# A change to a kernel

A Trainium2 kernel in raw Bass. Each change is traced through the code before it is run; then its result is given, and at the end why.

## The inputs

From the reference program:

~~~python
kernel_name = 'mk_decoder_preln_d1_seqx_r8_d90bc3'
~~~

The reference program's inputs, by name, type and shape:

~~~text
x: float32 [64, 64, 128]
ctx_1024: float32 [64, 64, 128]
L0_attn_W_DQ: float32 [128, 32]
L0_attn_b_DQ: float32 [32]
L0_attn_W_UQ: float32 [32, 1024]
L0_attn_b_UQ: float32 [1024]
L0_attn_W_DKV: float32 [128, 32]
L0_attn_b_DKV: float32 [32]
L0_attn_W_UK: float32 [32, 1024]
L0_attn_b_UK: float32 [1024]
L0_attn_W_UV: float32 [32, 1024]
L0_attn_b_UV: float32 [1024]
L0_attn_W_QR: float32 [32, 256]
L0_attn_b_QR: float32 [256]
L0_attn_W_KR: float32 [128, 32]
L0_attn_b_KR: float32 [32]
L0_attn_W_O: float32 [1024, 128]
L0_attn_b_O: float32 [128]
L0_xattn_Wg: float32 [128, 8]
L0_xattn_bg: float32 [8]
L0_xattn_W1: float32 [8, 128, 512]
L0_xattn_b1: float32 [8, 512]
L0_xattn_W2: float32 [8, 512, 128]
L0_xattn_b2: float32 [8, 128]
L0_ffn_gate_w: float32 [32, 128]
L0_ffn_gate_bias: float32 [32]
L0_ffn_w_gate: float32 [32, 64, 128]
L0_ffn_w_up: float32 [32, 64, 128]
L0_ffn_w_down: float32 [32, 128, 64]
L0_ffn_sh_gate: float32 [128, 128]
L0_ffn_sh_up: float32 [128, 128]
L0_ffn_sh_down: float32 [128, 128]
~~~

## The kernel

This version passes the check below. Parts that the changes do not touch are left out, as marked.

~~~python
import math
from contextlib import ExitStack
import concourse.bass as bass
from concourse import mybir
F32 = mybir.dt.float32
F32R = mybir.dt.float32r
ALU = mybir.AluOpType
ACT = mybir.ActivationFunctionType
AX = mybir.AxisListType
ds = bass.ds
P = 128
T, D = 4096, 128
NT = T // P
ST = 512
NS = T // ST
TPS = ST // P
S = 64
SPT = P // S
H, DK, DC, DR = 8, 128, 32, 32
QR = DC + 1
KV = DC + DR
KS = 3 * DC + 2
KLOW = slice(2 * DC, KS - 1)
E1, F1 = 8, 512
FB = F1 // P
# ... lines 26 to 29 left out
GR, GE, TOPG = 8, 4, 4
NG = NC2 // 4 * 3 + 1
NP = 4
DEPTH = 6
RAWS = 4
SCALE2 = 2.5
EPS = 1e-5
SM_SCALE = 1.0 / math.sqrt(DK + DR)
HUGE = 1e30
LAG = (4, 3)
HLAG = (1, 1)
NB = (4, 6)
RB = 3
GATE_BANKS = ((0, 1, 4, 5), (0, 1))
SLOTS = (dict(accS=4, tp=6, x2=7, trstd=10, txn=13, txT_ps=15, txT=16, lg=17, sc=19,
# ... lines 45 to 47 left out
def since(p, buffers, chunks):
    if p >= buffers:
        return buffers
    before = max(q for q in range(chunks) if q % buffers == p % buffers)
    return p + chunks - before
class Chain:
    def __init__(self, eng, sem, per=0):
        self.eng, self.sem, self.per, self.base, self.k = eng, sem, per, 0, 0
    def round(self, j):
        self.base, self.k = j * self.per, 0
    def done(self, ins):
        self.k += 1
        ins.then_inc(self.sem, 1)
        self.eng.wait_ge(self.sem, self.base + self.k)
    def end(self):
        assert self.k == self.per, (self.k, self.per)
def decoder_kernel(nc, x, ctx_in, W_DQ, b_DQ, W_UQ, b_UQ, W_DKV, b_DKV, W_UK, b_UK, W_UV, b_UV, W_QR, b_QR,
                   W_KR, b_KR, W_O, b_O, Wg, bg, W1, b1, W2, b2, gate_w, gate_bias, w_gate, w_up, w_down,
                   sh_gate, sh_up, sh_down, out):
    def tiles(ap):
        return ap.rearrange("b s d -> (b s) d").rearrange("(t p) d -> p t d", p=P)
    def row(ap):
        return ap.rearrange("(o n) -> o n", o=1)
    def col(ap):
        return ap.rearrange("(n o) -> n o", o=1)
    x_v, out_v, ctx_v = tiles(x), tiles(out), tiles(ctx_in)
    with ExitStack() as stack:
        def allocator(st):
            return lambda name, shape, dt=F32: st.enter_context(nc.sbuf_tensor(name, shape, dt))
        sb = allocator(stack)
        bank = [stack.enter_context(nc.psum_tensor(f"bank{i}", [P, 512], F32)) for i in range(8)]
# ... lines 79 to 89 left out
        before = sb("before", [P, GR, GR])
# ... lines 91 to 99 left out
        with ExitStack() as outer:
            sb = allocator(outer)
            GA = sb("GA", [P, H, KS], F32R)
            GB = sb("GB", [KV + 2, H, KS], F32R)
# ... lines 104 to 108 left out
            bkv = sb("bkv", [2 * KV, 1])
            cqz = sb("cqz", [KS, 2, TPS, SPT, P], F32R)
            kvB = sb("kvB", [KV + 2, 2, ST], F32R)
            vh, vl = (sb(n, [P, 2, TPS * SPT, 2, 2, DC], F32R) for n in ("vh", "vl"))
            lgt, pick, pick2 = (sb(n, [P, NT, E1]) for n in ("lgt", "pick", "pick2"))
            best, key, wsum = (sb(n, [P, NT, 1]) for n in ("best", "key", "wsum"))
# ... lines 115 to 141 left out
            with ExitStack() as st:
# ... lines 143 to 146 left out
                kvS = a("kvS", [2 * KV, 2, ST], F32R)
                ckvD = a("ckvD", [DC, TPS * SPT, 2, S])
                kF = a("kF", [KS, 2, ST])
                kst = a("kst", [KS, 2, H, P], F32R)
                smax = a("smax", [P, NP, H, 1])
                sm = a("sm", [P, NP, H * S])
                rden = a("rden", [P, NP, H, 1])
                ph, pl = (a(n, [P, H * S], F32R) for n in ("ph", "pl"))
# ... lines 155 to 176 left out
        def hidden(k, part, p):
            b = p % NB[k]
            if k == 0:
                return hidden1[part][:, b, :]
            return (W2h, W2l)[part][:, b * FB:(b + 1) * FB, :].rearrange("p b d -> p (b d)")
        def gate_bank(k, p):
            return bank[GATE_BANKS[k][p % len(GATE_BANKS[k])]]
        def sem(name):
            return stack.enter_context(nc.semaphore(name))
# ... lines 186 to 201 left out
        A = {n: sem("at_" + n) for n in (
            "xn xb xnT_ps xnh xnl cq_ps cqh cq kv_ps kvh kv v_ps vh v k_ps kh kl kvB s_ps sm exp p pT_ps ph pl "
            "u_ps uh ul o_ps x1 mvs max sum rden").split()}
        F = [{n: sem(f"f{k}_{n}") for n in (
            "up gate bc act m1 t hh hl dn acc accS tp x2 pstat prstd pxn pxT_ps fxh fxl chl c_ps cT chain tchain "
            "tstat trstd txn txT_ps txT lg sc").split()} for k in (1, 2)]
        s_out = sem("out_done")
        N_SMALL = 16 * (4 + 3 + 1 + 2 + 3 + 4 + 2 + 6)
        NCH = (NC1, NC2)
        def f2_dst(g):
            if g < NG - 1:
                hi, lo = ((Gh, Gl), (Uh, Ul), (Dh, Dl))[g // 4]
                c = g % 4 * 4
                return [(hi[:, c:c + 4, :], lo[:, c:c + 4, :], slice(0, 4))]
            return [(hi[:, NP2:NC2, :], lo[:, NP2:NC2, :], slice(n, n + 1))
                    for n, (hi, lo) in enumerate(((Gh, Gl), (Uh, Ul), (Dh, Dl)))]
        def f2_bank(g):
            return bank[6 + g % 2][:, :].rearrange("p (a b) -> p a b", a=4)
        def apart(dve):
            dve.memset(spare[:, :], 0.0)
        def supertile(n, s):
            return (n - s) // TPS + s // TPS if isinstance(n, int) else pair_of[0] * 2 + s // TPS
        pair_of = [None]
        def tokens(ap, b):
            return ap.rearrange("p (k b s) -> p k b s", b=SPT, s=S)[:, :, b, :]
        def attention(eng, slot, head_stage, slot_rest, after=None, at_end=None, reads_head=False,
                      early_head=False):
            tiles = 2 * TPS
            mr_parity = lambda s: (1 + (s - 1) // TPS) % 2
            def body(j, first=False, last=False):
                pair_of[0] = j
                for s in range(tiles):
                    n = j * tiles + s
                    live = lambda n, back: not (first and s < back)
                    ahead = not (last and s >= TPS)
                    m = 2 * j + 1 + s // TPS
                    if reads_head:
# ... lines 239 to 241 left out
                        if has and early:
                            head_stage(mr, mr_parity(s), stage)
                        slot(n, s, live, None)
                        if has and not early:
                            head_stage(mr, mr_parity(s), stage)
                        slot_rest(n, s, live, None)
                    else:
                        m = m if ahead else None
                        slot(n, s, live, m)
                        if ahead and s % TPS < TPS - 1:
                            head_stage(m, (1 + s // TPS) % 2, s % TPS)
                        slot_rest(n, s, live, m if s % TPS == TPS - 1 else None)
                        if ahead and s % TPS == TPS - 1:
                            head_stage(m, (1 + s // TPS) % 2, s % TPS)
# ... lines 256 to 270 left out
            def load_ctx(i):
                sp.dma_start(cst[:, i % 2, :, :], ctx_v[:, i * TPS:(i + 1) * TPS, :]).then_inc(s_ctx[i % 2], 16)
            def load_raw(g):
                w, e = (w_gate, w_up, w_down)[g // 4], slice(g % 4 * 8, g % 4 * 8 + 8)
                if g < 8:
                    dst, src = raw[:, g % RAWS, :, :], w[e].rearrange("e i h -> (e i) h").rearrange(
                        "(j p) h -> p j h", p=P)
                else:
                    dst = raw[:, g % RAWS, :, :].rearrange("p b h -> p (b h)").rearrange("p (e i) -> p e i", e=8)
                    src = w[e].rearrange("e h i -> h e i")
                sp.dma_start(dst, src).then_inc(s_raw[g % RAWS], 16)
# ... lines 282 to 318 left out
        def _(pool):
            ch = Chain(pool, s_pchain)
            def split(high, low, src):
                ch.done(pool.tensor_scalar(high, src, 1.0, 0.0, ALU.mult, ALU.add))
                return pool.tensor_tensor(low, src, high.bitcast(F32), ALU.subtract)
# ... lines 324 to 358 left out
            def split_w(n):
                pool.wait_ge(s_stage[n % 2], 16 * (n // 2 + 1))
                wh, wl = (W1h, W1l) if n < E1 else (W2h, W2l)
                c = n % E1 * FB
                split(wh[:, c:c + FB, :].rearrange("p b d -> p (b d)"), wl[:, c:c + FB, :].rearrange("p b d -> p (b d)"),
                      stage[:, n % 2, :]).then_inc(s_split, 1)
            pool.wait_ge(s_obias, 1)
            def add_obias(m):
                pool.wait_ge(A["xn"], m + 1)
                xs = x_all[:, ds(m * TPS, TPS), :]
                pool.tensor_tensor(xs, xs, obias[:, :].unsqueeze(1).to_broadcast([P, TPS, D]), ALU.add)\
                    .then_inc(A["xb"], 1)
                pool.wait_ge(A["xb"], m + 1)
            def low_keys(n, s, half):
                pool.wait_ge(A["kh"], 2 * n + half + 1)
                at = kst[KLOW, s % 2, 4 * half:4 * half + 4, :].rearrange("p h t -> p (h t)")
                pool.tensor_tensor(at, kF[KLOW, half, :], at.bitcast(F32), ALU.subtract).then_inc(A["kl"], 1)
                pool.wait_ge(A["kl"], 2 * n + half + 1)
            def copy_kv(m, q):
                pool.wait_ge(A["kvh"], m + 1)
                kv = kvS[0:KV, q, :].bitcast(F32)
                pool.tensor_tensor(kvB[0:KV, q, :], kv, one[0:KV, :].to_broadcast([KV, ST]), ALU.mult).then_inc(A["kvB"], 1)
                pool.wait_ge(A["kvB"], m + 1)
# ... lines 382 to 394 left out
            def normalise_p(n, s):
                pool.wait_ge(A["rden"], n + 1)
                at = sm[:, s % NP, :].rearrange("p (h t) -> p h t", h=H)
                pool.tensor_tensor(at, at, rden[:, s % NP, :, :].to_broadcast([P, H, S]), ALU.mult)\
                    .then_inc(A["p"], 1)
                pool.wait_ge(A["p"], n + 1)
# ... lines 401 to 406 left out
            def rstd(f, stat, name, mv, j):
                pool.wait_ge(f[stat], j + 1)
                pool.tensor_tensor(mv[:, :, 1], mv[:, :, 1], meps[:, :], ALU.add).then_inc(f[name], 1)
                pool.wait_ge(f[name], 2 * j + 1)
                pool.tensor_tensor(mv[:, :, 1], mv[:, :, 1], mhalf[:, 0:TPS], ALU.pow).then_inc(f[name], 1)
# ... lines 412 to 416 left out
                def body(i, first=False, last=False):
                    for p in range(chunks):
                        if k == 0 and first and p % FB == 0:
                            split_w(E1 + p // FB)
                        if k == 0 and not first and p == slots["trstd"]:
                            rstd(f, "tstat", "trstd", mvt, i - 1)
                        if not last and p == slots["prstd"]:
                            rstd(f, "pstat", "prstd", mvp, i + 1)
                        pool.wait_ge(f["hh"], i * chunks + p + 1)
                        pool.tensor_tensor(hidden(k, 1, p), t_s[:, p % RB, :], hidden(k, 0, p).bitcast(F32),
                                           ALU.subtract).then_inc(f["hl"], 1)
# ... lines 428 to 435 left out
        def _(act):
            def copy(dst, src):
                return act.activation(dst, src, ACT.Copy)
            for dst, b in ((wq_a, b_UQ), (wk_a, b_UK), (wv_a, b_UV)):
                act.dma_start(dst[DC:QR, :, :], b.rearrange("(o h k) -> o h k", o=1, h=H)).then_inc(s_small, 16)
            wkv_v = wkv_f[:, :].rearrange("p (r k) -> p r k", r=2)
            small = [(wdq_f[:, :].rearrange("p (r c) -> p r c", r=3), W_DQ.unsqueeze(1).to_broadcast([P, 3, DC])),
                     (wkv_v[:, :, 0:DC], W_DKV.unsqueeze(1).to_broadcast([P, 2, DC])),
                     (wkv_v[:, :, DC:KV], W_KR.unsqueeze(1).to_broadcast([P, 2, DR]))]
            small += [(bq[r * DC:(r + 1) * DC, :], col(b_DQ)) for r in range(3)]
            small += [(bkv[r * KV:r * KV + DC, :], col(b_DKV)) for r in range(2)]
            small += [(bkv[r * KV + DC:(r + 1) * KV, :], col(b_KR)) for r in range(2)]
            small += [(wqr_a[0:DC, :, DC:2 * DC], W_QR.rearrange("c (h r) -> c h r", h=H)),
                      (wqr_a[DC:QR, :, DC:2 * DC], b_QR.rearrange("(o h r) -> o h r", o=1, h=H)),
                      (wg_a[:, :], Wg), (bo_row[:, :], row(b_O)),
                      (brow[:, :], row(bg)), (gbrow[:, :], row(gate_bias)),
                      (b1f[:, :], b1.rearrange("e (b p) -> (e b) p", p=P)), (gwf[:, :], gate_w)]
            for dst, src in small:
                act.dma_start(dst, src).then_inc(s_small, 16)
            act.wait_ge(s_zero, 1)
            for half in range(2):
                act.dma_start(b2f[half * E2:half * E2 + 2 * E1:2, :], b2).then_inc(s_b2in, 16)
            act.wait_ge(s_rows, 1)
            copy(gbias[:, :], bank[7][:, 64:64 + E2])
            copy(bgb[:, :], bank[7][:, 128:128 + E1])
            copy(b1T[:, :], bank[6][:, 0:NC1])
            copy(gwT[:, :], bank[6][:, 128:128 + E2]).then_inc(s_rowsS, 1)
            heads = [bank[3 + n][:, 0:H * QR].rearrange("p (h c) -> p h c", h=H) for n in range(3)]
            act.wait_ge(s_hps, 1)
            copy(hq[:, :, 0:3 * DC].rearrange("p h (r c) -> p h r c", r=3),
                 heads[0][:, :, 0:DC].unsqueeze(2).to_broadcast([P, H, 3, DC]))
            copy(hq[:, :, 3 * DC:KS], heads[0][:, :, DC:QR].to_broadcast([P, H, 2])).then_inc(s_hT, 1)
            act.wait_ge(s_hps, 2)
            copy(hk[:, :, :], heads[1]).then_inc(s_hT, 1)
            act.wait_ge(s_hps, 3)
            act.wait_ge(s_consts, 8)
            for j in range(2):
                for r in range(2):
                    copy(hv[:, j:H:2, r, j, :], heads[2][:, j:H:2, 0:DC])
            copy(hvb[:, :, :], heads[2][:, :, DC:QR]).then_inc(s_hT, 1)
            act.wait_ge(s_gps, 1)
            for half in range(2):
                gp = bank[3 + half][0:QR, 0:4 * KS].rearrange("p (h c) -> p h c", h=4)
                hs = slice(4 * half, 4 * half + 4)
                copy(gt[0:DC, hs, :], gp[0:DC, :, :])
                copy(kbh[DC:QR, hs, :], gp[DC:QR, :, :])
            qr = bank[5][DC:2 * DC, 0:H * QR].rearrange("p (h c) -> p h c", h=H)
            copy(gt[DC:2 * DC, :, 0:3 * DC].rearrange("p h (r c) -> p h r c", r=3),
                 qr[:, :, 0:DC].unsqueeze(2).to_broadcast([DC, H, 3, DC]))
            copy(gt[DC:2 * DC, :, 3 * DC:KS], qr[:, :, DC:QR].to_broadcast([DC, H, 2])).then_inc(s_gt, 1)
            act.wait_ge(s_gps, 2)
            copy(Novh[:, :, :], bank[7][:, :].rearrange("p (k d) -> p k d", k=H // 2)).then_inc(s_G, 1)
            for i in range(NS):
                act.wait_ge(s_ctp, i + 1)
                copy(cxT[i % 2], bank[i % 2][:, :]).then_inc(s_cxT, 1)
            act.wait_ge(s_ops, 1)
            copy(obias[:, :], bank[6][:, 384:384 + D]).then_inc(s_obias, 1)
            def head_stage(m, q, stage):
                if stage == 0:
                    act.wait_ge(A["xnT_ps"], m + 1)
                    copy(xnh[:, :], bank[1][:, :]).then_inc(A["xnh"], 1)
                if stage == 1:
                    act.wait_ge(A["cq_ps"], m + 1)
                    for b in range(SPT):
                        ins = act.activation(cqz[0:3 * DC, q, :, b, b * S:(b + 1) * S],
                                             tokens(bank[1][0:3 * DC, :], b), ACT.Identity, bias=bq[:, :])
                    ins.then_inc(A["cqh"], 1)
                if stage == 2:
                    act.wait_ge(A["kv_ps"], m + 1)
                    act.activation(kvS[:, q, :], bank[1][:, :], ACT.Identity, bias=bkv[:, :])
                    act.activation(ckvD[:, :, :, :], bank[1][0:DC, :].rearrange("p (b s) -> p b s", s=S).unsqueeze(2)
                                   .to_broadcast([DC, TPS * SPT, 2, S]), ACT.Identity, bias=bkv[0:DC, :])\
                        .then_inc(A["kvh"], 1)
                if stage == 3:
                    act.wait_ge(A["v_ps"], m + 1)
                    vp = bank[1][:, 0:TPS * SPT * DC].rearrange("p (b c) -> p b c", c=DC)
                    for j in range(2):
                        at = slice(j * S, (j + 1) * S)
                        ins = copy(vh[at, q, :, :, j, :], vp[at, :, :].unsqueeze(2).to_broadcast(
                            [S, TPS * SPT, 2, DC]))
                    ins.then_inc(A["vh"], 1)
            def slot(n, s, live, m):
                if live(n, 5):
                    act.wait_ge(A["u_ps"], n - 5 + 1)
                    copy(uS[:, :, :], bank[7][:, :].rearrange("p (k t) -> p k t", t=P)).then_inc(A["uh"], 1)
                if live(n, 2):
                    act.wait_ge(A["sm"], n - 2 + 1)
                    at = sm[:, (s - 2) % NP, :]
                    act.activation(at, at, ACT.Exp, scale=SM_SCALE).then_inc(A["exp"], 1)
            def slot_rest(n, s, live, m):
                if live(n, 4):
                    act.wait_ge(A["pT_ps"], n - 4 + 1)
                    copy(ph[:, :], bank[6][:, :]).then_inc(A["ph"], 1)
                if live(n, 0):
                    for half in range(2):
                        act.wait_ge(A["k_ps"], 2 * n + half + 1)
                        copy(kst[:, s % 2, 4 * half:4 * half + 4, :].rearrange("p h t -> p (h t)"),
                             bank[2 + half][0:KS, :])
                        if live(n, 1):
                            act.wait_ge(A["kl"], 2 * (n - 1) + half + 1)
                        copy(kF[KLOW, half, :], bank[2 + half][KLOW, :]).then_inc(A["kh"], 1)
            for stage_ in range(4):
                head_stage(0, 0, stage_)
            def router1_exp(k):
                if k == 3:
                    act.wait_ge(s_shift, 1)
                    act.activation(lgt[:, :, :], lgt[:, :, :], ACT.Exp).then_inc(s_exp1, 1)
            attention(act, slot, head_stage, slot_rest, at_end=router1_exp, reads_head=True, early_head=True)
            for k in range(2):
                f, slots, chunks = F[k], SLOTS[k], NCH[k]
                def prep_x(j):
                    act.wait_ge(f["pxT_ps"], j + 1)
                    copy(fxh[:, ds((j % 2) * ST, ST)], bank[7][:, :]).then_inc(f["fxh"], 1)
                def prep_c(j):
                    act.wait_ge(f["c_ps"], j + 1)
                    copy(cT[:, ds((j % 2) * ST, ST)], bank[7][0:2 * E2, :]).then_inc(f["cT"], 1)
                def acc_out(j):
                    if k == 0:
                        act.wait_ge(f["acc"], j + 1)
                    else:
                        act.wait_ge(f["dn"], (j + 1) * chunks)
                    copy(accS[:, :], bank[6][:, :]).then_inc(f["accS"], 1)
                def tail_x(j):
                    act.wait_ge(f["txT_ps"], j + 1)
                    copy(xTt[:, :], bank[7][:, :]).then_inc(f["txT"], 1)
                def tail_sc(j):
                    act.wait_ge(f["lg"], j + 1)
                    act.activation(scores[:, ds(j * TPS, TPS), :],
                                   bank[7][:, 0:TPS * E2].rearrange("p (t e) -> p t e", t=TPS),
                                   ACT.Sigmoid).then_inc(f["sc"], 1)
                def high(n, p, wrapped):
                    act.wait_ge(f["t"], n + 1)
                    if p >= NB[k] or wrapped:
                        act.wait_ge(f["dn"], n - since(p, NB[k], chunks) + 1)
                    copy(hidden(k, 0, p), t_s[:, p % RB, :]).then_inc(f["hh"], 1)
                def body(i, first=False, last=False):
                    for p in range(chunks):
                        n = i * chunks + p
                        if not first and p == slots["accS"]:
                            acc_out(i - 1)
                        if k == 0 and not first and p == slots["txT"]:
                            tail_x(i - 1)
                        if k == 0 and not first and p == slots["sc"]:
                            tail_sc(i - 1)
                        if not last and p == slots["pxT"]:
                            prep_x(i + 1)
                        if not last and p == slots["cT"]:
                            prep_c(i + 1)
                        act.wait_ge(f["gate"], n + 1)
                        if not first or p >= RB:
# ... lines 586 to 609 left out
        def _(dve):
            tt, ts = dve.tensor_tensor, dve.tensor_scalar
            ch = Chain(dve, s_dchain)
            ch.done(dve.memset(cqz[:, :, :, :, :].bitcast(F32), 0.0))
            for b in range(SPT):
                for q in range(2):
                    dve.memset(cqz[3 * DC:KS, q, :, b, b * S:(b + 1) * S].bitcast(F32), 1.0)
            dve.memset(kvB[KV:KV + 2, :, :].bitcast(F32), 1.0)
            for g in range(NG):
# ... lines 619 to 630 left out
            ch.done(ins)
            for t in range(NT):
                ins = dve.bn_aggr(mv1[:, t, :], st6[:, t, :])
            ins.then_inc(s_stat, 1)
            dve.wait_ge(s_gt, 1)
            for half in range(2):
                hs = slice(4 * half, 4 * half + 4)
                ins = tt(kbl[DC:QR, hs, :], bank[3 + half][DC:QR, 0:4 * KS].rearrange("p (h c) -> p h c", h=4),
                         kbh[DC:QR, hs, :].bitcast(F32), ALU.subtract)
            ins.then_inc(s_kb, 1)
            dve.wait_ge(s_small, N_SMALL)
            dve.wait_ge(s_G, 1)
            tt(bo_row[:, :], bank[6][0:1, 256:256 + D], bo_row[:, :], ALU.add).then_inc(s_orow, 1)
            tt(Novl[:, :, :], bank[7][0:2 * DC, :].rearrange("p (k d) -> p k d", k=H // 2),
               Novh[0:2 * DC, :, :].bitcast(F32), ALU.subtract).then_inc(s_nlow, 1)
            dve.wait_ge(s_rowsS, 1)
            dve.wait_ge(s_lg1, NS)
            tt(lgt[:, :, :], bank[2][:, 0:NT * E1].rearrange("p (t e) -> p t e", t=NT),
               bgb[:, :].unsqueeze(1).to_broadcast([P, NT, E1]), ALU.add).then_inc(s_lgt, 1)
            def router1_best():
                dve.wait_ge(s_lgt, 1)
                dve.wait_ge(s_consts, 8)
                rev_b = rev[:, :].unsqueeze(1).to_broadcast([P, NT, E1])
                def first_of(dst, values, top, k):
                    ch.done(dve.tensor_reduce(top[:, :, :], values, AX.X, ALU.max))
                    ch.done(tt(dst[:, :, :], values, top[:, :, :].to_broadcast([P, NT, E1]), ALU.is_equal))
                    ch.done(tt(dst[:, :, :], dst[:, :, :], rev_b, ALU.mult))
                    ch.done(dve.tensor_reduce(k[:, :, :], dst[:, :, :], AX.X, ALU.max))
                    ch.done(tt(dst[:, :, :], dst[:, :, :], k[:, :, :].to_broadcast([P, NT, E1]), ALU.is_equal))
                first_of(pick, lgt[:, :, :], best, key)
                ch.done(dve.scalar_tensor_tensor(pick2[:, :, :], pick[:, :, :], -HUGE, lgt[:, :, :], ALU.mult,
                                                 ALU.add))
                first_of(pick2, pick2[:, :, :], wsum, key)
                tt(lgt[:, :, :], lgt[:, :, :], best[:, :, :].to_broadcast([P, NT, E1]), ALU.subtract)\
                    .then_inc(s_shift, 1)
                ch.done(tt(pick[:, :, :], pick[:, :, :], pick2[:, :, :], ALU.add))
            def router1_weights():
                dve.wait_ge(s_exp1, 1)
                ch.done(tt(pick[:, :, :], lgt[:, :, :], pick[:, :, :], ALU.mult))
                ch.done(dve.tensor_reduce(wsum[:, :, :], pick[:, :, :], AX.X, ALU.add))
                ch.done(dve.reciprocal(wsum[:, :, :], wsum[:, :, :]))
                ch.done(tt(pick[:, :, :], pick[:, :, :], wsum[:, :, :].to_broadcast([P, NT, E1]), ALU.mult))
                dve.tensor_copy(c1[:, :, :].rearrange("p t (e q) -> p (t e) q", q=2),
                                pick[:, :, :].rearrange("p t e -> p (t e)").unsqueeze(2)
                                .to_broadcast([P, NT * E1, 2])).then_inc(s_c1, 1)
            dve.wait_ge(s_rstd1, 1)
            dve.wait_ge(s_kbrow, 32)
            dve.wait_ge(s_gsplit, 2)
            stt = dve.scalar_tensor_tensor
            def normalise1(m):
                dve.tensor_copy(mvs[:, :, :], mv1[:, ds(m * TPS, TPS), :]).then_inc(A["mvs"], 1)
                dve.wait_ge(A["mvs"], m + 1)
                for t in range(TPS):
                    ins = ts(xn[:, t, :].unsqueeze(1), x_all[:, ds(m * TPS + t, 1), :], mvs[:, t, 0:1], mvs[:, t, 1:2],
                             ALU.subtract, ALU.mult)
                ins.then_inc(A["xn"], 1)
            def head_stage(m, q, stage):
                if stage == 0:
                    dve.wait_ge(A["xnh"], m + 1)
                    tt(xnl[:, :], bank[1][:, :], xnh[:, :].bitcast(F32), ALU.subtract).then_inc(A["xnl"], 1)
                if stage == 1:
                    dve.wait_ge(A["cqh"], m + 1)
                    for b in range(SPT):
                        at = cqz[DC:2 * DC, q, :, b, b * S:(b + 1) * S]
                        ins = stt(at, tokens(bank[1][DC:2 * DC, :], b), bq[DC:2 * DC, :], at.bitcast(F32),
                                  ALU.add, ALU.subtract)
                    ins.then_inc(A["cq"], 1)
                if stage == 2:
                    dve.wait_ge(A["kvh"], m + 1)
                    at = kvS[KV:2 * KV, q, :]
                    stt(at, bank[1][KV:2 * KV, :], bkv[KV:2 * KV, :], at.bitcast(F32), ALU.add, ALU.subtract)\
                        .then_inc(A["kv"], 1)
                if stage == 3:
                    dve.wait_ge(A["vh"], m + 1)
                    vp = bank[1][:, 0:TPS * SPT * DC].rearrange("p (b c) -> p b c", c=DC)
                    for j in range(2):
                        at = slice(j * S, (j + 1) * S)
                        ins = tt(vl[at, q, :, :, j, :], vp[at, :, :].unsqueeze(2).to_broadcast(
                            [S, TPS * SPT, 2, DC]), vh[at, q, :, :, j, :].bitcast(F32), ALU.subtract)
                    ins.then_inc(A["v"], 1)
            def slot(n, s, live, m):
                if live(n, 2):
                    b = (s - 2) % NP
                    dve.wait_ge(A["s_ps"], n - 2 + 1)
                    sc = bank[4 + (s - 2) % 2][:, :].rearrange("p (h t) -> p h t", h=H)
                    dve.tensor_reduce(smax[:, b, :, :], sc, AX.X, ALU.max).then_inc(A["max"], 1)
                    dve.wait_ge(A["max"], n - 2 + 1)
                    tt(sm[:, b, :].rearrange("p (h t) -> p h t", h=H), sc, smax[:, b, :, :].to_broadcast([P, H, S]),
                       ALU.subtract).then_inc(A["sm"], 1)
                if live(n, 6):
                    if (s - 6) % TPS == 0:
                        dve.wait_ge(A["xb"], supertile(n - 6, s - 6) + 1)
                    dve.wait_ge(A["o_ps"], n - 6 + 1)
                    xs = x_all[:, ds(n - 6, 1), :]
                    tt(xs, xs, bank[0][:, 0:D].unsqueeze(1), ALU.add).then_inc(A["x1"], 1)
            def slot_rest(n, s, live, m):
                if live(n, 5):
                    dve.wait_ge(A["uh"], n - 5 + 1)
                    tt(uS[2 * DC:P, :, :], bank[7][2 * DC:P, :].rearrange("p (k t) -> p k t", t=P),
                       uS[2 * DC:P, :, :].bitcast(F32), ALU.subtract).then_inc(A["ul"], 1)
                if live(n, 2):
                    b = (s - 2) % NP
                    dve.wait_ge(A["exp"], n - 2 + 1)
                    dve.tensor_reduce(smax[:, b, :, :], sm[:, b, :].rearrange("p (h t) -> p h t", h=H), AX.X, ALU.add)\
                        .then_inc(A["sum"], 1)
                    dve.wait_ge(A["sum"], n - 2 + 1)
                    dve.reciprocal(rden[:, b, :, :], smax[:, b, :, :]).then_inc(A["rden"], 1)
                if live(n, 4):
                    dve.wait_ge(A["ph"], n - 4 + 1)
                    tt(pl[:, :], bank[6][:, :], ph[:, :].bitcast(F32), ALU.subtract).then_inc(A["pl"], 1)
            normalise1(0)
            for stage_ in range(4):
                head_stage(0, 0, stage_)
            normalise1(1)
            attention(dve, slot, head_stage, slot_rest, after=normalise1, reads_head=True,
                      at_end=lambda k: router1_best() if k == 1 else None)
            router1_weights()
            dve.wait_ge(A["x1"], NT)
            dve.wait_ge(s_c1, 1)
            ch.done(dve.memset(chl[:, :, :].bitcast(F32), 0.0))
            for k in range(2):
                f, slots, chunks = F[k], SLOTS[k], NCH[k]
                pc = Chain(dve, f["chain"], (2, 20)[k])
                tc = Chain(dve, f["tchain"], 1)
                def stats(j, st_buf, mv, chain, out_name):
                    for t in range(TPS):
                        ins = dve.bn_stats(st_buf[:, t, :], x_all[:, ds(j * TPS + t, 1), :].rearrange("p a d -> p (a d)"))
                    chain.done(ins)
                    apart(dve)
                    for t in range(TPS):
                        ins = dve.bn_aggr(mv[:, t, :], st_buf[:, t, :])
                    ins.then_inc(f[out_name], 1)
                def normalise(j, dst, mv, rstd, out_name):
                    dve.wait_ge(f[rstd], 2 * (j + 1))
                    for t in range(TPS):
                        ins = ts(dst[:, t, :].unsqueeze(1), x_all[:, ds(j * TPS + t, 1), :], mv[:, t, 0:1],
                                 mv[:, t, 1:2], ALU.subtract, ALU.mult)
                    ins.then_inc(f[out_name], 1)
                def low_x(j):
                    dve.wait_ge(f["fxh"], j + 1)
                    at = ds((j % 2) * ST, ST)
                    tt(fxl[:, at], bank[7][:, :], fxh[:, at].bitcast(F32), ALU.subtract).then_inc(f["fxl"], 1)
                def residual(j):
                    dve.wait_ge(f["tp"], j + 1)
                    xs = x_all[:, ds(j * TPS, TPS), :]
                    tt(xs, xs, bank[7][:, :].rearrange("p (t d) -> p t d", t=TPS), ALU.add).then_inc(f["x2"], 1)
                def split_c1(j):
                    cj = c1[:, ds(j * TPS, TPS), :]
                    pc.done(dve.tensor_copy(chl[:, :, 0:2 * E1], cj))
                    tt(chl[:, :, E2:E2 + 2 * E1], cj, chl[:, :, 0:2 * E1].bitcast(F32), ALU.subtract)\
                        .then_inc(f["chl"], 1)
                def route_groups(j):
                    pc.done(tt(sb_s[:, :, :], scores[:, ds(j * TPS, TPS), :],
                               gbias[:, :].unsqueeze(1).to_broadcast([P, TPS, E2]), ALU.add))
                    v = sb_s[:, :, :].rearrange("p t (g e) -> p (t g) e", e=GE)
                    tt(pairs[:, :, 0:3], v[:, :, 0:3], v[:, :, 1:4], ALU.add)
                    tt(pairs[:, :, 3:5], v[:, :, 0:2], v[:, :, 2:4], ALU.add)
                    pc.done(tt(pairs[:, :, 5:6], v[:, :, 0:1], v[:, :, 3:4], ALU.add))
                    pc.done(dve.tensor_reduce(gsc[:, :, :].rearrange("p t g -> p (t g)"), pairs[:, :, :], AX.X, ALU.max))
                def route_rank(j):
                    other = gsc[:, :, :].unsqueeze(2).to_broadcast([P, TPS, GR, GR])
                    own = gsc[:, :, :].unsqueeze(3).to_broadcast([P, TPS, GR, GR])
                    tt(cmp1[:, :, :, :], other, own, ALU.is_gt)
                    pc.done(tt(cmp2[:, :, :, :], other, own, ALU.is_equal))
                    pc.done(tt(cmp2[:, :, :, :], cmp2[:, :, :, :],
                               before[:, :, :].unsqueeze(1).to_broadcast([P, TPS, GR, GR]), ALU.mult))
                    pc.done(tt(cmp1[:, :, :, :], cmp1[:, :, :, :], cmp2[:, :, :, :], ALU.add))
                    pc.done(dve.tensor_reduce(grank[:, :, :, :], cmp1[:, :, :, :], AX.X, ALU.add))
                    pc.done(ts(grank[:, :, :, :], grank[:, :, :, :], float(TOPG), None, ALU.is_lt))
# ... lines 800 to 813 left out
                def route_weights(j):
                    pc.done(tt(rep[:, :, :], rep[:, :, :], scores[:, ds(j * TPS, TPS), :], ALU.mult))
                    pc.done(dve.tensor_reduce(csum[:, :, :], rep[:, :, :], AX.X, ALU.add))
                    pc.done(ts(csum[:, :, :], csum[:, :, :], 1e-20, None, ALU.add))
                    pc.done(dve.reciprocal(csum[:, :, :], csum[:, :, :]))
                    pc.done(ts(csum[:, :, :], csum[:, :, :], SCALE2, None, ALU.mult))
                    pc.done(tt(rep[:, :, :], rep[:, :, :], csum[:, :, :].to_broadcast([P, TPS, E2]), ALU.mult))
                    pc.done(dve.tensor_copy(chl[:, :, 0:E2], rep[:, :, :]))
                    tt(chl[:, :, E2:2 * E2], rep[:, :, :], chl[:, :, 0:E2].bitcast(F32), ALU.subtract)\
                        .then_inc(f["chl"], 1)
# ... lines 824 to 843 left out
                def tail_step(p, j):
                    if p == slots["x2"]:
                        residual(j)
                        if k == 0:
                            tc.round(j)
                            dve.wait_ge(f["x2"], j + 1)
                            apart(dve)
                            stats(j, st6t, mvt, tc, "tstat")
                    if k == 0 and p == slots["txn"]:
                        normalise(j, xnt, mvt, "trstd", "txn")
# ... lines 854 to 888 left out
        def _(pe):
            mm = pe.matmul
            def transpose(dst, src):
                n = src.shape[0]
                return pe.transpose(dst, src, ident[0:n, 0:n])
            pe.wait_ge(s_consts, 8)
            for g in range(NG):
                if g < NG - 1:
                    pe.wait_ge(s_raw[g % RAWS], 16 * (g // RAWS + 1))
                else:
                    pe.wait_ge(s_rsh, 16 * 3)
                if g >= 2:
                    pe.wait_ge(s_f2l, g - 1)
                if g < NG - 1:
                    for c in range(4):
                        ins = transpose(f2_bank(g)[:, c, :], raw[:, g % RAWS, c, :])
                else:
                    for c in range(3):
                        ins = transpose(f2_bank(g)[:, c, :], rsh[:, c, :])
                ins.then_inc(s_f2ps, 1)
            pe.wait_ge(s_small, N_SMALL)
            pe.wait_ge(s_f2l, NG)
            for at, r in ((64, gbrow), (128, brow)):
                mm(bank[7][:, at:at + r.shape[1]], ones_r[:, :], r[:, :], start=True, stop=True)
            transpose(bank[6][:, 0:NC1], b1f[:, :])
            transpose(bank[6][:, 128:128 + E2], gwf[:, :]).then_inc(s_rows, 1)
            for n, w in enumerate((wq_a, wk_a, wv_a)):
                for h in range(H):
                    ins = transpose(bank[3 + n][:, h * QR:(h + 1) * QR], w[:, h, :])
                ins.then_inc(s_hps, 1)
            pe.wait_ge(s_hT, 3)
            for h in range(H):
                mm(bank[3 + h // 4][0:QR, h % 4 * KS:(h % 4 + 1) * KS], hk[:, h, :], hq[:, h, :], start=True, stop=True)
            for h in range(H):
                ins = transpose(bank[5][0:2 * DC, h * QR:(h + 1) * QR], wqr_a[:, h, :])
            ins.then_inc(s_gps, 1)
            pe.wait_ge(s_rowsS, 1)
            for h in range(H):
                mm(bank[7][:, h // 2 * D:(h // 2 + 1) * D], hv[:, h, :, :, :].rearrange("p r j c -> p (r j c)"),
                   wo_a[:, h, :], start=(h % 2 == 0), stop=(h % 2 == 1))
            for h in range(H):
                ins = mm(bank[6][0:1, 256:256 + D], hvb[:, h, :], wo_a[:, h, :], start=(h == 0), stop=(h == H - 1))
            ins.then_inc(s_gps, 1)
            def context(i):
                pe.wait_ge(s_ctx[i % 2], 16 * (i // 2 + 1))
                if i >= 2:
                    pe.wait_ge(s_cxT, i - 1)
                for t in range(TPS):
                    ins = transpose(bank[i % 2][:, t * P:(t + 1) * P], cst[:, i % 2, t, :])
                ins.then_inc(s_ctp, 1)
            context(0)
            for i in range(NS):
                if i + 1 < NS:
                    context(i + 1)
                if i == 0:
                    pe.wait_ge(s_orow, 1)
                    mm(bank[6][:, 384:384 + D], ones_r[:, :], bo_row[:, :], start=True, stop=True).then_inc(s_ops, 1)
                pe.wait_ge(s_cxT, i + 1)
                for t in range(TPS):
                    at = (i * TPS + t) * E1
                    ins = mm(bank[2][:, at:at + E1], cxT[i % 2][:, t * P:(t + 1) * P], wg_a[:, :],
                             start=True, stop=True)
                ins.then_inc(s_lg1, 1)
            pe.wait_ge(s_obias, 1)
            pe.wait_ge(s_nlow, 1)
            pe.wait_ge(s_lgt, 1)
            pe.wait_ge(s_gsplit, 2)
            pe.wait_ge(s_kbrow, 32)
            def three(dst, wh, wl, xh, xl, start=True, stop=True):
                mm(dst, wh, xh, start=start, stop=False)
                mm(dst, wh, xl, start=False, stop=False)
                return mm(dst, wl, xh, start=False, stop=stop)
            def head_stage(m, q, stage):
                if stage == 0:
                    pe.wait_ge(A["xn"], m + 1)
                    if not (isinstance(m, int) and m == 0):
                        pe.wait_ge(A["v"], m)
                    for t in range(TPS):
                        ins = transpose(bank[1][:, t * P:(t + 1) * P], xn[:, t, :])
                    ins.then_inc(A["xnT_ps"], 1)
                if stage == 1:
                    pe.wait_ge(A["xnl"], m + 1)
                    three(bank[1][0:3 * DC, :], wdqh[:, :], wdql[:, :], xnh[:, :], xnl[:, :]).then_inc(A["cq_ps"], 1)
                if stage == 2:
                    pe.wait_ge(A["cq"], m + 1)
                    three(bank[1][:, :], wkvh[:, :], wkvl[:, :], xnh[:, :], xnl[:, :]).then_inc(A["kv_ps"], 1)
                if stage == 3:
                    for b in range(TPS * SPT):
                        ins = transpose(bank[1][:, b * DC:(b + 1) * DC], ckvD[:, b, :, :].rearrange("p j s -> p (j s)"))
                    ins.then_inc(A["v_ps"], 1)
            def slot(n, s, live, m):
                if live(n, 6):
                    pe.wait_ge(A["ul"], n - 6 + 1)
                    if live(n, 7):
                        pe.wait_ge(A["x1"], n - 6)
                    for c in range(H // 2):
                        mm(bank[0][:, 0:D], uS[:, c, :], Novh[:, c, :], start=(c == 0), stop=False)
                        ins = mm(bank[0][:, 0:D], uS[0:2 * DC, c, :], Novl[:, c, :], start=False, stop=(c == H // 2 - 1))
                    ins.then_inc(A["o_ps"], 1)
                if live(n, 5):
                    if (s - 5) % TPS == 0:
                        pe.wait_ge(A["v"], supertile(n - 5, s - 5) + 1)
                    pe.wait_ge(A["pl"], n - 5 + 1)
                    q = (s - 5) // TPS % 2
                    for b in range(SPT):
                        v, w = (z[:, q, (s - 5) % TPS * SPT + b, :, :, :].rearrange("p r j c -> p (r j c)")
                                for z in (vh, vl))
                        ins = three(tokens(bank[7][:, :], b), v, w, tokens(ph[:, :], b), tokens(pl[:, :], b))
                    ins.then_inc(A["u_ps"], 1)
                if live(n, 4):
                    pe.wait_ge(A["p"], n - 4 + 1)
                    for c in range(H // 2):
                        ins = transpose(bank[6][:, c * P:(c + 1) * P], sm[:, (s - 4) % NP, c * P:(c + 1) * P])
                    ins.then_inc(A["pT_ps"], 1)
                if live(n, 0):
                    q, at = s // TPS % 2, slice(s % TPS * P, (s % TPS + 1) * P)
                    if s % TPS == 0:
                        pe.wait_ge(A["kv"], supertile(n, s) + 1)
                        pe.wait_ge(A["kvB"], supertile(n, s) + 1)
                    for half in range(2):
                        if live(n, 1):
                            pe.wait_ge(A["kh"], 2 * (n - 1) + half + 1)
                        for h in range(4 * half, 4 * half + 4):
                            dst = bank[2 + half][0:KS, h % 4 * P:(h % 4 + 1) * P]
                            mm(dst, GA[:, h, :], kvS[:, q, at], start=True, stop=False)
                            ins = mm(dst, GB[:, h, :], kvB[:, q, at], start=False, stop=True)
                        ins.then_inc(A["k_ps"], 1)
            def slot_rest(n, s, live, m):
                if live(n, 1):
                    if m is not None:
                        pe.wait_ge(A["kv"], m + 1)
                    t, q = (s - 1) % TPS, (s - 1) // TPS % 2
                    if t == 0:
                        pe.wait_ge(A["cq"], supertile(n - 1, s - 1) + 1)
                    pe.wait_ge(A["kl"], 2 * n)
                    for b in range(SPT):
                        ins = mm(bank[4 + (s - 1) % 2][:, :].rearrange("p (h t) -> p h t", h=H), cqz[:, q, t, b, :],
                                 kst[:, (s - 1) % 2, :, b * S:(b + 1) * S], start=(b == 0), stop=(b == SPT - 1))
                    ins.then_inc(A["s_ps"], 1)
            for stage_ in range(4):
                if stage_ == 3:
                    pe.wait_ge(A["kv"], 1)
                head_stage(0, 0, stage_)
            attention(pe, slot, head_stage, slot_rest)
            for k in range(2):
                f, slots, chunks, lag = F[k], SLOTS[k], NCH[k], LAG[k]
                def up_product(i, p, first):
                    n = i * chunks + p
                    at = ds((i % 2) * ST, ST)
                    xh, xl = fxh[:, at], fxl[:, at]
                    if p == 0:
                        pe.wait_ge(f["fxl"], i + 1)
                        pe.wait_ge(f["cT"], i + 1)
                    banks = len(GATE_BANKS[k])
                    if not first or p >= banks:
                        pe.wait_ge(f["act"], n - since(p, banks, chunks) + 1)
                    wrapped = not first or p >= 2
                    if k == 0 and p % FB == 0 and (not first or p >= 2 * FB):
                        pe.wait_ge(f["t"], n - FB)
                    gh, gl = (W1h, W1l) if k == 0 else (Gh, Gl)
                    three(gate_bank(k, p)[:, :], gh[:, p, :], gl[:, p, :], xh, xl).then_inc(f["gate"], 1)
                    if wrapped and k == 1:
                        pe.wait_ge(f["t"], n - since(p, 2, chunks) + 1)
                    if k == 1:
                        three(bank[4 + p % 2][:, :], Uh[:, p, :], Ul[:, p, :], xh, xl).then_inc(f["up"], 1)
                        if p < NP2:
                            mm(bank[2 + p % 2][:, :], sel[:, p, :], cT[:, at], start=True, stop=True)\
                                .then_inc(f["bc"], 1)
                    elif p % FB == 0:
                        mm(bank[2 + p // FB % 2][:, :], sel[:, p // FB, :], cT[:, at], start=True, stop=True)\
                            .then_inc(f["bc"], 1)
                def down_product(j, p, first):
                    n = j * chunks + p
                    if k == 0 and first and p % FB == 0:
                        pe.wait_ge(s_split, E1 + p // FB + 1)
                    pe.wait_ge(f["hl"], n + 1)
                    if p == 0 and not first:
                        pe.wait_ge(f["accS"], j)
                    wh, wl = (W2h, W2l) if k == 0 else (Dh, Dl)
                    last = p == chunks - 1
                    ins = three(bank[6][:, :], wh[:, p, :], wl[:, p, :], hidden(k, 0, p), hidden(k, 1, p),
                                start=(p == 0), stop=(last and k == 1))
                    ins.then_inc(f["dn"], 1)
                    if last and k == 0:
                        c = cT[:, ds((j % 2) * ST, ST)]
                        mm(bank[6][:, :], b2h[:, :], c, start=False, stop=False)
                        mm(bank[6][:, :], b2l[:, :], c, start=False, stop=True).then_inc(f["acc"], 1)
                def to_tokens(j):
                    pe.wait_ge(f["accS"], j + 1)
                    for t in range(TPS):
                        ins = transpose(bank[7][:, t * P:(t + 1) * P], accS[:, t * P:(t + 1) * P])
                    ins.then_inc(f["tp"], 1)
                def tail_x(j):
                    pe.wait_ge(f["txn"], j + 1)
                    for t in range(TPS):
                        ins = transpose(bank[7][:, t * P:(t + 1) * P], xnt[:, t, :])
                    ins.then_inc(f["txT_ps"], 1)
                def tail_logits(j):
                    pe.wait_ge(f["txT"], j + 1)
                    for t in range(TPS):
                        ins = mm(bank[7][:, t * E2:(t + 1) * E2], xTt[:, t * P:(t + 1) * P], gwT[:, :],
                                 start=True, stop=True)
                    ins.then_inc(f["lg"], 1)
                def prep_x(j, after_tail):
                    pe.wait_ge(f["pxn"], j + 1)
                    if k == 0 and after_tail:
                        pe.wait_ge(f["sc"], j - 1)
                    for t in range(TPS):
                        ins = transpose(bank[7][:, t * P:(t + 1) * P], xnp[:, t, :])
                    ins.then_inc(f["pxT_ps"], 1)
                def wait_prep_c(j):
                    pe.wait_ge(f["fxl"], j + 1)
                    pe.wait_ge(f["chl"], j + 1)
                def prep_c(j):
                    for t in range(TPS):
                        ins = transpose(bank[7][0:2 * E2, t * P:(t + 1) * P], chl[:, t, :].bitcast(F32))
                    ins.then_inc(f["c_ps"], 1)
# ... lines 1106 to 1124 left out
                if k == 1:
                    pe.wait_ge(F[0]["sc"], NS)
                else:
                    pe.wait_ge(s_split, E1)
# ... lines 1129 to 1142 left out
_INS = ["x", "ctx_1024", "L0_attn_W_DQ", "L0_attn_b_DQ", "L0_attn_W_UQ", "L0_attn_b_UQ", "L0_attn_W_DKV",
# ... lines 1144 to 1147 left out
def kernel(**inputs):
# ... lines 1149 to 1153 left out
    for name in _INS:
        a = _np.ascontiguousarray(inputs[name])
        arrays[f"in_{name}"] = a
        args.append(nc.dram_tensor(f"in_{name}", a.shape, mybir.dt.from_np(a.dtype), kind="ExternalInput").ap())
    args.append(nc.dram_tensor("out_0", (64, 64, 128), F32, kind="ExternalOutput").ap())
# ... lines 1159 to 1162 left out
~~~

## The check

Each version is built for the chip and then run in the instruction-level simulator with its race detector on. The run must end, and the outputs must be finite and agree with the reference within bounds. A version can fail by a data race, a semaphore race, a deadlock, NaN or inf, wrong values, a read of memory that it has not written, or a refusal by the build. The simulator fills memory that was never written with NaN and refuses most reads of bytes that still belong to an earlier tile.

## Change 1, to the kernel above

~~~diff
--- before.py
+++ after.py
@@ -508,7 +508,7 @@
                         .then_inc(A["kvh"], 1)
                 if stage == 3:
                     act.wait_ge(A["v_ps"], m + 1)
-                    vp = bank[1][:, 0:TPS * SPT * DC].rearrange("p (b c) -> p b c", c=DC)
+                    vp = bank[5][:, 0:TPS * SPT * DC].rearrange("p (b c) -> p b c", c=DC)
                     for j in range(2):
                         at = slice(j * S, (j + 1) * S)
                         ins = copy(vh[at, q, :, :, j, :], vp[at, :, :].unsqueeze(2).to_broadcast(
@@ -702,7 +702,7 @@
                         .then_inc(A["kv"], 1)
                 if stage == 3:
                     dve.wait_ge(A["vh"], m + 1)
-                    vp = bank[1][:, 0:TPS * SPT * DC].rearrange("p (b c) -> p b c", c=DC)
+                    vp = bank[5][:, 0:TPS * SPT * DC].rearrange("p (b c) -> p b c", c=DC)
                     for j in range(2):
                         at = slice(j * S, (j + 1) * S)
                         ins = tt(vl[at, q, :, :, j, :], vp[at, :, :].unsqueeze(2).to_broadcast(
@@ -712,7 +712,7 @@
                 if live(n, 2):
                     b = (s - 2) % NP
                     dve.wait_ge(A["s_ps"], n - 2 + 1)
-                    sc = bank[4 + (s - 2) % 2][:, :].rearrange("p (h t) -> p h t", h=H)
+                    sc = bank[4][:, :].rearrange("p (h t) -> p h t", h=H)
                     dve.tensor_reduce(smax[:, b, :, :], sc, AX.X, ALU.max).then_inc(A["max"], 1)
                     dve.wait_ge(A["max"], n - 2 + 1)
                     tt(sm[:, b, :].rearrange("p (h t) -> p h t", h=H), sc, smax[:, b, :, :].to_broadcast([P, H, S]),
@@ -961,8 +961,6 @@
             def head_stage(m, q, stage):
                 if stage == 0:
                     pe.wait_ge(A["xn"], m + 1)
-                    if not (isinstance(m, int) and m == 0):
-                        pe.wait_ge(A["v"], m)
                     for t in range(TPS):
                         ins = transpose(bank[1][:, t * P:(t + 1) * P], xn[:, t, :])
                     ins.then_inc(A["xnT_ps"], 1)
@@ -974,7 +972,7 @@
                     three(bank[1][:, :], wkvh[:, :], wkvl[:, :], xnh[:, :], xnl[:, :]).then_inc(A["kv_ps"], 1)
                 if stage == 3:
                     for b in range(TPS * SPT):
-                        ins = transpose(bank[1][:, b * DC:(b + 1) * DC], ckvD[:, b, :, :].rearrange("p j s -> p (j s)"))
+                        ins = transpose(bank[5][:, b * DC:(b + 1) * DC], ckvD[:, b, :, :].rearrange("p j s -> p (j s)"))
                     ins.then_inc(A["v_ps"], 1)
             def slot(n, s, live, m):
                 if live(n, 6):
@@ -1020,9 +1018,11 @@
                     t, q = (s - 1) % TPS, (s - 1) // TPS % 2
                     if t == 0:
                         pe.wait_ge(A["cq"], supertile(n - 1, s - 1) + 1)
+                    if live(n, 2):
+                        pe.wait_ge(A["sm"], n - 1)
                     pe.wait_ge(A["kl"], 2 * n)
                     for b in range(SPT):
-                        ins = mm(bank[4 + (s - 1) % 2][:, :].rearrange("p (h t) -> p h t", h=H), cqz[:, q, t, b, :],
+                        ins = mm(bank[4][:, :].rearrange("p (h t) -> p h t", h=H), cqz[:, q, t, b, :],
                                  kst[:, (s - 1) % 2, :, b * S:(b + 1) * S], start=(b == 0), stop=(b == SPT - 1))
                     ins.then_inc(A["s_ps"], 1)
             for stage_ in range(4):
~~~

### Trace

1. Hunks in order.
 - ACT `head_stage` stage 3: `vp` reads `bank[5]` instead of `bank[1]`, columns 0 to 255.
 - DVE `head_stage` stage 3: the same move.
 - DVE `slot`: scores `sc` are read from `bank[4]` for every tile, where parity chose bank 4 or 5.
 - PE stage 0: the wait `A["v"] >= m` for m > 0 is removed.
 - PE stage 3: the eight `ckvD` transposes go to `bank[5]`.
 - PE `slot_rest`: a new `pe.wait_ge(A["sm"], n - 1)` under `live(n, 2)`; scores go to `bank[4]` only.

2. Names and shapes. Writer (PE) and readers (ACT, DVE) of v all moved to bank 5 under the same view: 8 blocks of 32 columns, 128 partitions. Writer and reader of scores both moved to bank 4. No printed `bank[4 + ...]` remains in attention. The operands stay PE to PSUM, and PSUM read by ACT or DVE with one PSUM tensor input. The new accesses are legal.

3. Can PE overwrite bank 4 while DVE still reads it? At slot n PE writes tile n-1; the previous content is tile n-2. DVE reads it twice, in `tensor_reduce` and then in the subtraction that carries `.then_inc(A["sm"], 1)`. Tile 0 makes sm 1, so tile n-2 makes sm n-1.
 - n=1: no wait, no earlier score tile.
 - n=2: tile 1 is written after sm >= 1, so tile 0 has been read.
 - n=17: tile 16 is written after sm >= 16, so tile 15 has been read.
 - n=32: tile 31 needs sm >= 31, so tile 30 has been read.
 The reduce is earlier on the same DVE queue and its own `A["max"]` wait precedes the subtraction. The threshold is exact.

4. Does the new wait make a cycle? PE at n waits for DVE's sm of tile n-2, done in DVE `slot` n. That needs `s_ps >= n-1`, given by PE in `slot_rest` n-1. DVE runs the sm work first in its slot, before `o_ps`, and its head stage follows the slot because `early_head` is not passed to DVE. Before that DVE needs its iteration n-1: `uh` of n-6, `exp` of n-3, `ph` of n-5. Those come from ACT, fed by PE slot n-1 or earlier; ACT's `slot_rest` n-1 needs `k_ps` of n-1 from PE slot n-1 and Pool's `kl` of n-2. Nothing needs PE's `slot_rest` n. At n=2, PE has published s_ps 1 at n=1, DVE raises sm to 1, and PE goes on. At n=32 the increment wanted is tile 30's, from scores PE published at n=31. The chain runs forward.

5. Does removing `A["v"] >= m` leave bank 1 unprotected at stage 0? Its last content is now the kv product of m-1. Readers: ACT `kvS` and `ckvD` (`kvh`), then DVE `stt` (`kv`), which waits for `kvh`. So `kv >= m` covers both.
 - m=1, s=0: the prologue has `pe.wait_ge(A["kv"], 1)` before stage 3.
 - m=2, s=4 of pair 0: at s=3 `slot_rest` received m=1 and waited `kv >= 2`.
 - m=2j+1 at s=0: the preceding s=7 waited `kv >= 2j+1`.
 - m=7: the preceding trip waited `kv >= 7`.
 The kv wait stands before stage 0 every time.

6. Can stage 3 of m overwrite bank 5 while v of m-1 is being read? The readers finish with `A["v"] >= m`, no longer waited for at stage 0. PE's u waits give only `v >= 2j` at s=1 and `v >= 2j+1` at s=5, so for m=2j+1 at s=3 they come too late. Another wait must close it: just before stage 3, `slot_rest` waits `kv >= m+1`. DVE emits kv of m at stage 2 of m, after its stage 3 of m-1, which read bank 5. The Trainium skill's PSUM page calls the VectorE queue strict FIFO, and the kernel already signals only the last instruction of several, so kv of m signals after those reads. PE's earlier stage 1 and 2 waits on `xnl` and `cq` are also DVE increments of m. ACT's read is covered because DVE waited `vh` first. For m=1: kv 2 follows v 1. For m=7: kv 8 follows v 7. No access pair stays open.

7. Who held bank 5 before the first v write, now in the prologue? ACT's `qr` copies ending in `s_gt`, and earlier the `hv` and `hvb` copies. ACT then goes through the cxT copies to `s_obias`, and PE waits `s_obias >= 1` before attention. DVE's `kbl` reads banks 3 and 4 only; bank 4's first score write still has the intervening DVE chain it had. The bytes of bank 5 read by v are freshly written by the transposes.

8. Phase end. `GATE_BANKS[0]` uses banks 4 and 5. PE waits for v of supertile 7 before its u products, so bank 5 is read by then; `p` for the last tile follows exp and sm, so bank 4 is read too. Both close on the PE queue.

9. Other uses of the removed wait. `vh`/`vl` are reused every second supertile. For m=2j+1, tile 8j-1's u reads slot 1 at s=4, while ACT may refill it after `v_ps` at s=3; the order depends on `early` in the omitted lines 239-241, and the removed wait concerned the previous supertile, not this reuse. `ckvD` is rewritten at ACT stage 2 after ACT waited `v_ps` of m-1. `xnh` and `xnl` of the next supertile come only after PE's own `xnT_ps`, issued after the kv products, and the Trainium skill says matmuls complete in program order. `sm` and `smax` keep NP=4 slots and their waits are untouched.

10. Semaphores. `A["sm"]` is incremented by DVE alone, and thresholds rise by one per tile. An extra waiting engine creates no ambiguous increment. The expression `n - 1` is of the kind already given to PE waits such as `n - 6`.

11. Weighing. The riskiest new access is the bank 5 transpose of stage 3, closed by `pe.wait_ge(A["kv"], m + 1)` with DVE's order of v before the next kv. Bank 4's single buffer is closed by the exact sm wait. The omitted parts of `attention` (tail drain, `mr` and `early`) are the remaining uncertainty. The forecast is a pass.

Verdict before the run: it passes the check (chance of passing: 88 in 100).

### Result

The version passed the check.

## Why change 1 passed

A near version failed with a data race:

~~~text
PsumBankConflict: PSUM bank conflict (core 0): Activation READ(bank0) and the earlier DVE READ(bank0) both use PSUM bank 0, partitions 0-31, and nothing orders them: the earlier instruction is DVE instruction #177 and engine Activation is only synchronized with DVE instructions through #176.
Prior Instruction I-3034 : DVE TensorTensor out=[dt.float32@x_all_set:R[DVE_tmp_3041][[4096, 128], [1, 128]]] in=[dt.float32@x_all_set:R[DVE_tmp_3041][[4096, 128], [1, 128]], dt.float32@bank0_set:[[512, 128], [1, 128]]] op=AluOpType.add  update:S[at_x1]++1
[cut]
~~~

From that version to this one:

~~~diff
--- before.py
+++ after.py
@@ -509,5 +509,5 @@
                 if stage == 3:
                     act.wait_ge(A["v_ps"], m + 1)
-                    vp = bank[0][:, D:D + TPS * SPT * DC].rearrange("p (b c) -> p b c", c=DC)
+                    vp = bank[5][:, 0:TPS * SPT * DC].rearrange("p (b c) -> p b c", c=DC)
                     for j in range(2):
                         at = slice(j * S, (j + 1) * S)
@@ -703,5 +703,5 @@
                 if stage == 3:
                     dve.wait_ge(A["vh"], m + 1)
-                    vp = bank[0][:, D:D + TPS * SPT * DC].rearrange("p (b c) -> p b c", c=DC)
+                    vp = bank[5][:, 0:TPS * SPT * DC].rearrange("p (b c) -> p b c", c=DC)
                     for j in range(2):
                         at = slice(j * S, (j + 1) * S)
@@ -713,5 +713,5 @@
                     b = (s - 2) % NP
                     dve.wait_ge(A["s_ps"], n - 2 + 1)
-                    sc = bank[4 + (s - 2) % 2][:, :].rearrange("p (h t) -> p h t", h=H)
+                    sc = bank[4][:, :].rearrange("p (h t) -> p h t", h=H)
                     dve.tensor_reduce(smax[:, b, :, :], sc, AX.X, ALU.max).then_inc(A["max"], 1)
                     dve.wait_ge(A["max"], n - 2 + 1)
@@ -973,5 +973,5 @@
                 if stage == 3:
                     for b in range(TPS * SPT):
-                        ins = transpose(bank[0][:, D + b * DC:D + (b + 1) * DC], ckvD[:, b, :, :].rearrange("p j s -> p (j s)"))
+                        ins = transpose(bank[5][:, b * DC:(b + 1) * DC], ckvD[:, b, :, :].rearrange("p j s -> p (j s)"))
                     ins.then_inc(A["v_ps"], 1)
             def slot(n, s, live, m):
@@ -1019,7 +1019,9 @@
                     if t == 0:
                         pe.wait_ge(A["cq"], supertile(n - 1, s - 1) + 1)
+                    if live(n, 2):
+                        pe.wait_ge(A["sm"], n - 1)
                     pe.wait_ge(A["kl"], 2 * n)
                     for b in range(SPT):
-                        ins = mm(bank[4 + (s - 1) % 2][:, :].rearrange("p (h t) -> p h t", h=H), cqz[:, q, t, b, :],
+                        ins = mm(bank[4][:, :].rearrange("p (h t) -> p h t", h=H), cqz[:, q, t, b, :],
                                  kst[:, (s - 1) % 2, :, b * S:(b + 1) * S], start=(b == 0), stop=(b == SPT - 1))
                     ins.then_inc(A["s_ps"], 1)
~~~

The easiest place to break was the v block's bank. In stage 3 ACT waits only for `A["v_ps"]`, and PE issues those transposes after `pe.wait_ge(A["kv"], m + 1)`, so ACT knows DVE's work only up to what that chain and ACT's own earlier waits, such as those on `A["sm"]`, carry.

In the near version v sat in `bank[0][:, D:...]`. That is the bank DVE reads in `tt(xs, xs, bank[0][:, 0:D]...)`, the instruction that updates `at_x1`. The message names an Activation read and that DVE TensorTensor: both use bank 0, partitions 0-31, and ACT is synchronized with DVE only through #176, not #177. The columns differ, but the rule is per bank and partitions. The message states it for two reads, and the Trainium skill's PSUM page agrees, reads against reads included.

Here v has bank 5 to itself in attention: ACT reads first, DVE waits for `vh`, and PE returns only after `kv >= m + 1`, which DVE raises after its v reads of m-1. Vacating bank 5 puts all scores in bank 4. The added `pe.wait_ge(A["sm"], n - 1)` holds tile n-1's scores until DVE has read tile n-2. Bank 1 at stage 0 is covered by the preceding `kv` wait. On a chip: not run.

The trace in hindsight. The forecast was right. Step 6 decided it: the u waits are too low for m-1, and `pe.wait_ge(A["kv"], m + 1)` orders both v readers before PE rewrites bank 5. Step 3's threshold recounts exactly (n=2 needs 1, n=32 needs 31), and step 5's `kv` chain covers the removed `v` wait. The trace treats bank sharing between engines as PE against readers; the read-against-read pair of ACT and DVE that broke the near version no longer shares a bank, since v has left bank 0, and the ACT and DVE reads of v in bank 5 are ordered by the `vh` and `kv` waits. Steps 4 (DVE head placement), 8 (drain slots) and 9 (refill of `vh`, depending on `early`) leaned on left-out lines; the pass settles those doubts for the simulator only.

To carry over. When a change moves data into another PSUM bank, list every engine that touches that bank in any columns, reads included, and find the wait that orders each pair; where a double buffer becomes single, recount the wait that frees it.
